# A change to a kernel

A Trainium2 kernel in Tile. Each change is traced through the code before it is run; then its result is given, and at the end why.

## The inputs

From the reference program:

~~~python
kernel_name = 'mk_xattn_ffn_d1_seqx_r4_f78b94'
~~~

The reference program's inputs, by name, type and shape:

~~~text
x: float32 [4, 512, 256]
ctx_1024: float32 [4, 1024, 256]
mask_BxS2_ik0: int32 [4, 1024]
L0_xattn_w_q: float32 [256, 256]
L0_xattn_w_k: float32 [256, 256]
L0_xattn_w_v: float32 [256, 256]
L0_xattn_w_o: float32 [256, 256]
L0_ffn_ln1_weight: float32 [256]
L0_ffn_ln1_bias: float32 [256]
L0_ffn_ln2_weight: float32 [256]
L0_ffn_ln2_bias: float32 [256]
L0_ffn_qkv_weight: float32 [384, 256]
L0_ffn_proj_weight: float32 [256, 256]
L0_ffn_router_weight: float32 [8, 256]
L0_ffn_moe_w1: float32 [8, 256, 512]
L0_ffn_moe_w2: float32 [8, 512, 256]
~~~

## The kernel

This version passes the check below. Parts that the changes do not touch are left out, as marked.

~~~python
from contextlib import ExitStack
import concourse.bass as bass
import concourse.tile as tile
from concourse import mybir
from concourse._compat import with_exitstack
F32 = mybir.dt.float32
I32 = mybir.dt.int32
AF = mybir.ActivationFunctionType
ALU = mybir.AluOpType
AX = mybir.AxisListType
PSUM = bass.MemoryType.PSUM
ENGINE = mybir.EngineType
P = 128
B, S, SK, D = 4, 512, 1024, 256
H, DK, KVH, REP = 16, 16, 4, 4
E, F = 8, 512
NQT = S // P
NKC = SK // P
NC = H // 4
KC = D // P
M = B * NC
EPS = 1e-5
SCALE = 0.25
MASKED = -40000.0
AHEAD = 10
FEW = 0.5
PAIRED = 8 * M - AHEAD
VRING = 12
KRING = 3
ROW = D + E + 1
TOKENS = B * S
FAR = 1.0e6
FIRST, SECOND = 9, 17
SHARED = 2 * E * KC * F + FIRST * ROW + 2 * D + 2 * S + 3 * D
LISTS = (FIRST, SECOND - FIRST, 39 - SECOND)
ORDERED = {ENGINE.PE, ENGINE.Activation, ENGINE.DVE, ENGINE.Pool, ENGINE.SP}
C_ROPE = 0
C_FOLD = C_ROPE + SK
C_ID = C_FOLD + P
C_DEN = C_ID + P
C_SPREAD = C_DEN + NC * H
C_KROWS = C_SPREAD + NC * P
C_QROW = C_KROWS + P
C_MAXROW = C_QROW + P
C_RANK = C_MAXROW + P
C_END = C_RANK + E
class Plan:
    VECTOR = 2.0
    def __init__(self):
        self.pieces = []
    def add(
        self, cost, first, last, f, *args, behind=None, lag=1, also=None, vector=0, slack=0
    ):
        waits = [(n, l) for n, l in ((behind, lag), (also, 1)) if n is not None]
        self.pieces.append([cost, first, last, f, args, waits, None, vector, slack])
        return len(self.pieces) - 1
    def chain(self, first, last, pieces, behind=None, other=()):
        slack = last - first - sum(p[1] for p in pieces)
        at = first
        chain = []
        for n, (cost, lag, vector, f, args) in enumerate(pieces):
            at += lag
            behind = self.add(
                cost,
                at,
                at + max(slack * (n + 1) // len(pieces), 0),
                f,
                *args,
                behind=behind,
                lag=lag,
                also=other[min(n + 3, len(other) - 1)] if other else None,
                vector=vector,
            )
            chain.append(behind)
        return chain
    def spread(self, start, end):
        steps = {T: [] for T in range(start, end)}
        left = sorted(range(len(self.pieces)), key=lambda n: (self.pieces[n][2], n))
        for T in range(start, end):
            rate, total = 0.0, 0.0
            for n in left:
                total += self.pieces[n][0]
                rate = max(rate, total / max(self.pieces[n][2] - T + 1, 1))
            taken = taken_vector = 0.0
            for n in list(left):
                cost, first, last, f, args, waits, _, vector, _ = self.pieces[n]
                done = [(self.pieces[k][6], lag) for k, lag in waits]
                if first > T or not all(d is not None and d + lag <= T for d, lag in done):
                    continue
                if last > T and cost and taken and taken + cost / 2 > rate:
                    continue
                if last > T and vector and taken_vector + vector > self.VECTOR:
                    continue
                self.pieces[n][6] = T
                left.remove(n)
                taken += cost
                taken_vector += vector
        assert not left, [self.pieces[n] for n in left]
        self.cost = self.level(start, end)
        for n in sorted(range(len(self.pieces)), key=lambda n: (self.pieces[n][2], n)):
            steps[self.pieces[n][6]].append(tuple(self.pieces[n][3:5]))
        return steps
    @staticmethod
    def length(T, cost, vector):
        if T < 0:
            return 0.1 * (cost + vector)
        own, vectors = (3.3, 2.5) if T < PAIRED else (2.2, 0.0)
        tensor = max(own + cost, 4.0 + 0.2 * cost if T < PAIRED else 0.0)
        late = max(vectors + vector - tensor, 0.0)
        return tensor + 0.7 * late + 0.1 * cost**2 + 0.05 * vector**2
    def level(self, start, end):
        cost, vector = dict.fromkeys(range(start, end), 0.0), dict.fromkeys(range(start, end), 0.0)
        follow = {n: [] for n in range(len(self.pieces))}
        for n, piece in enumerate(self.pieces):
            cost[piece[6]] += piece[0]
            vector[piece[6]] += piece[7]
            for k, lag in piece[5]:
                follow[k].append((n, lag))
        def change(T, sign, piece):
            c, v = sign * piece[0], sign * piece[7]
            return self.length(T, cost[T] + c, vector[T] + v) - self.length(T, cost[T], vector[T])
        moved = True
        while moved:
            moved = False
            for n, piece in enumerate(self.pieces):
                at = piece[6]
                low = max([piece[1], start] + [self.pieces[k][6] + lag for k, lag in piece[5]])
                high = min([piece[2] + piece[8], end - 1] + [self.pieces[k][6] - lag for k, lag in follow[n]])
                gain = -change(at, -1, piece)
                for T in range(low, high + 1):
                    if T != at and change(T, 1, piece) < gain - 0.01:
                        gain, piece[6] = change(T, 1, piece), T
                if piece[6] != at:
                    moved = True
                    for T, sign in ((at, -1), (piece[6], 1)):
                        cost[T] += sign * piece[0]
                        vector[T] += sign * piece[7]
        return cost
@with_exitstack
def kernel_body(
    ctx: ExitStack,
    tc: tile.TileContext,
    x: bass.AP,
    ctxT: bass.AP,
    mask: bass.AP,
    wq: bass.AP,
    wk: bass.AP,
# ... lines 148 to 160 left out
):
    nc = tc.nc
    keep = ctx.enter_context(tc.tile_pool(name="keep", bufs=1))
    k2 = ctx.enter_context(tc.tile_pool(name="k2", bufs=2))
    k3 = ctx.enter_context(tc.tile_pool(name="k3", bufs=3))
    psw = ctx.enter_context(tc.tile_pool(name="psw", bufs=4, space=PSUM))
    pss = ctx.enter_context(tc.tile_pool(name="pss", bufs=3, space=PSUM))
    pso = ctx.enter_context(tc.tile_pool(name="pso", bufs=1, space=PSUM))
    ahead = [False]
    def bank(name, maxima=False):
        if ahead[0] and not maxima:
            return pss.tile([P, 512], F32, tag="s", name=name)
        return psw.tile([P, 512], F32, tag="w", name=name)
    ident = keep.tile([P, P], F32, name="ident")
    rank = keep.tile([P, E], F32, name="rank")
    xt = keep.tile([P, B, NQT, D], F32, name="xt")
    wo_sb = keep.tile([P, KC, D], F32, name="wo_sb")
    qkv_sb = keep.tile([P, KC, 384], F32, name="qkv_sb")
    proj_sb = keep.tile([P, KC, D], F32, name="proj_sb")
    router_sb = keep.tile([P, KC, E], F32, name="router_sb")
    ln_sb = keep.tile([P, 4, KC], F32, name="ln_sb")
    power = keep.tile([P, 1], F32, name="power")
    shared = keep.tile([P, SHARED], F32, name="shared")
    given = [0]
    def part(n, size):
        at = [given[0] + size * i for i in range(n)]
        given[0] += n * size
        return [shared[:, a : a + size] for a in at]
    WEIGHTS = E * KC * F
    SLOT = H * 2 * DK
# ... lines 191 to 208 left out
    def turn(ring):
        n = turns[id(ring)] = turns.get(id(ring), -1) + 1
        return ring[n % len(ring)]
    nc.gpsimd.memset(power, -0.5)
    def power_of(v, n, tag, name):
        r = k2.tile([P, n], F32, tag=f"r{tag}", name=f"r{name}")
        nc.gpsimd.tensor_tensor(r, v, power.to_broadcast([P, n]), ALU.pow)
        return r
    def newton(v, r, n, tag, name):
        s = k2.tile([P, n], F32, tag=f"s{tag}", name=f"s{name}")
        nc.vector.scalar_tensor_tensor(s, v, -0.5, r, ALU.mult, ALU.mult)
        nc.vector.tensor_tensor(s, s, r, ALU.mult)
        nc.vector.scalar_tensor_tensor(r, s, 1.5, r, ALU.add, ALU.mult)
    def statistics(src, n, tag, name):
        st = k2.tile([P, n, 6], F32, tag=f"st{tag}", name=f"st{name}")
        mv = k2.tile([P, n, 2], F32, tag=f"mv{tag}", name=f"mv{name}")
        for i in range(n):
            nc.vector.bn_stats(st[:, i, :], src(i))
            nc.vector.bn_aggr(mv[:, i, :], st[:, i, :])
        return mv
# ... lines 229 to 247 left out
    def wide(name, tag="wide", bufs=2):
        return k2.tile([P, KC, 2 * P], F32, tag=tag, name=name, bufs=bufs)
    def numbers(name, pattern, base, per_partition=0):
        n = 1
        for _, count in pattern:
            n *= count
        i = k2.tile([P, 64], I32, tag="numbers", name=f"{name}_i", bufs=1)
        nc.gpsimd.iota(i[:, 0:n], pattern=pattern, base=base, channel_multiplier=per_partition)
        f = keep.tile([P, n], F32, name=name)
        nc.gpsimd.tensor_copy(f, i[:, 0:n])
        return f
# ... lines 259 to 261 left out
    def prepare():
        token = named["token"] = numbers("token", [[P, B * NQT]], 0, 1)
        zeros = named["zeros"] = keep.tile([P, ROW], F32, name="zeros")
        nc.gpsimd.memset(zeros, 0.0)
        nc.gpsimd.tensor_copy(zeros[:, ROW - 1 : ROW], token[:, 0:1])
        ones = named["ones"] = keep.tile([P, P], F32, name="ones")
        nc.gpsimd.memset(ones, 1.0)
        before = named["before"] = keep.tile([P, P], F32, name="before")
# ... lines 270 to 276 left out
        base = named["base"] = keep.tile([P, E], F32, name="base")
        nc.gpsimd.tensor_copy(base, base0)
        earlier = named["earlier"] = keep.tile([P, E, E], F32, name="earlier")
# ... lines 280 to 285 left out
    def fill(e):
        filled.append(
            nc.sync.dma_start(
                out=table[e * TOKENS : (e + 1) * TOKENS, :].rearrange("(k p) w -> p k w", p=P),
                in_=named["zeros"].unsqueeze(1).to_broadcast([P, TOKENS // P, ROW]),
            )
        )
    def after(inst, others):
        for o in others:
            tc.add_manual_dep(
                inst.ins,
                o.ins.name,
                mybir.DependencyInfo(mybir.DependencyClass.Sync, mybir.DependencyReason.DATA),
                reason="rows of a table",
            )
    keys, values = {}, {}
    HALF = 2 * H
    def norms_of(b, h):
        n = f"n{b}_{h}"
        mv = statistics(lambda i: xt[:, b, 2 * h + i, :], 2, "n", n)
        v = k2.tile([P, 2, 2], F32, tag="vn", name=f"v{n}")
        nc.vector.tensor_scalar(v[:, 0, :], mv[:, :, 1], EPS, None, ALU.add)
        nc.vector.reciprocal(v[:, 1, :], v[:, 0, :])
        nc.vector.tensor_tensor(v[:, 1, :], v[:, 1, :], mv[:, :, 1], ALU.mult)
        nc.vector.tensor_scalar(v[:, 1, :], v[:, 1, :], EPS, None, ALU.add)
        flat = v.rearrange("p a t -> p (a t)")
        return mv, flat, power_of(flat, 4, "n", n)
    def norms_end(b, h, mv, flat, r):
        n = f"{b}_{h}"
        newton(flat, r, 4, "n", f"n{n}")
        both = k2.tile([P, 2], F32, tag="both", name=f"both{n}")
        back = k2.tile([P, 2], F32, tag="back", name=f"back{n}")
        minus = k2.tile([P, 2], F32, tag="minus2", name=f"minus2{n}")
        nc.vector.tensor_tensor(both, r[:, 0:2], r[:, 2:4], ALU.mult)
        nc.vector.tensor_tensor(back, flat[:, 2:4], r[:, 2:4], ALU.mult)
        nc.vector.scalar_tensor_tensor(minus, mv[:, :, 0], -1.0, both, ALU.mult, ALU.mult)
        return both, back, minus
    late = {}
    def products_of(name, b):
        if b < B - 1:
            return k2.tile([P, B - 1, HALF, DK], F32, tag="pr", name=name, bufs=1)
        return late["pool"].tile([P, B, HALF, DK], F32, tag="prlast", name=name, bufs=2)
    def half(b, h):
        n = f"{b}_{h}"
        last = b == B - 1
        mv, *rest = norms_of(b, h)
        yield "D1.7 G1.1"
        both, back, minus = norms_end(b, h, mv, *rest)
        t0 = 2 * h
        if last:
            yield "D1.1!"
        hn = k2.tile([P, 2, D], F32, tag="hn", name=f"hn{n}")
        for i in range(2):
            src = xt[:, b, t0 + i, :]
            of = slice(i, i + 1)
            if last:
                nc.scalar.activation(
                    hn[:, i, :], src, AF.Identity, bias=minus[:, of], scale=both[:, of]
                )
            else:
                nc.vector.tensor_scalar(
                    hn[:, i, :], src, mv[:, i, 0:1], both[:, of], ALU.subtract, ALU.mult
                )
        yield "A1.2!"
        hT = wide(f"hT{n}")
        transposed(hT, lambda i: hn[:, i, :], f"psh{n}", 0)
        yield "P0.5 A1.1!"
        if h == 0:
            keys[b] = keep.tile([P, NQT, KVH * DK], F32, tag=f"keys{b}", name=f"keys{b}")
            values[b] = keep.tile([P, NQT, KVH * DK], F32, tag=f"values{b}", name=f"values{b}")
        q = k2.tile([P, 2, D], F32, tag="q", name=f"q{n}", bufs=1)
        for i in range(2):
            ps = bank(f"psq{n}_{i}")
            for c in range(KC):
                nc.tensor.matmul(
                    ps[:, :384],
                    hT[:, c, i * P : (i + 1) * P],
                    qkv_sb[:, c, :],
                    start=(c == 0),
                    stop=(c == KC - 1),
                )
            nc.scalar.copy(q[:, i, :], ps[:, :D])
            copy = nc.scalar.copy if last else nc.vector.tensor_copy
            copy(keys[b][:, t0 + i, :], ps[:, D : D + KVH * DK])
            copy(values[b][:, t0 + i, :], ps[:, D + KVH * DK : 384])
            yield "P1.3 A0.9!"
        def of_batch(kv, j):
            return (
                kv[j][:, t0 : t0 + 2, :]
                .rearrange("p t (k d) -> p (t k) d", d=DK)
                .unsqueeze(2)
                .to_broadcast([P, 2 * KVH, REP, DK])
            )
        def grouped(x):
            return x.rearrange("p (k r) d -> p k r d", r=REP)
        if b == 0:
            yield
            yield
            yield
            at = k2.tile([P, HALF, DK], F32, tag="at", name=f"at{n}", bufs=1)
            nc.gpsimd.tensor_copy(grouped(at), of_batch(values, 0))
            yield
        else:
            def engine(j):
                return nc.vector if last and j % 2 else nc.gpsimd
            pr = products_of(f"pr{n}", b)
            for j in range(b + 1):
                engine(j).tensor_tensor(
                    grouped(pr[:, j]),
                    grouped(q.rearrange("p i (h d) -> p (i h) d", d=DK)),
                    of_batch(keys, j),
                    ALU.mult,
                )
            yield "D1.5|G2.4"
            sc = k2.tile([P, B, HALF], F32, tag="sc", name=f"sc{n}")[:, 0 : b + 1, :]
            top = k2.tile([P, HALF], F32, tag="top", name=f"top{n}")
            by_head = sc.rearrange("p j n -> p n j")
            over = [P, b + 1, HALF]
            nc.vector.tensor_reduce(sc, pr[:, 0 : b + 1], AX.X, ALU.add)
            nc.vector.tensor_reduce(top, by_head, AX.X, ALU.max)
            nc.vector.tensor_tensor(sc, sc, top.unsqueeze(1).to_broadcast(over), ALU.subtract)
            if last:
                yield "D3!"
            nc.scalar.activation(sc, sc, AF.Exp, scale=SCALE)
            yield "A2.9"
            nc.vector.tensor_reduce(top, by_head, AX.X, ALU.add)
            nc.vector.reciprocal(top, top)
            nc.vector.tensor_tensor(sc, sc, top.unsqueeze(1).to_broadcast(over), ALU.mult)
            yield "D1"
            at = k2.tile([P, HALF, DK], F32, tag="at", name=f"at{n}", bufs=1)
            pr = products_of(f"pv{n}", b)
            for j in range(b + 1):
                engine(j).tensor_tensor(
                    grouped(pr[:, j] if j or last else at),
                    of_batch(values, j),
                    sc[:, j, :]
                    .rearrange("p (k r) -> p k r", r=REP)
                    .unsqueeze(3)
                    .to_broadcast([P, 2 * KVH, REP, DK]),
                    ALU.mult,
                )
            if last:
                yield "D1.5|G2.4"
                nc.vector.tensor_reduce(
                    at.rearrange("p n d -> p (n d)"),
                    pr.rearrange("p j n d -> p (n d) j"),
                    AX.X,
                    ALU.add,
                )
            for j in range(1, 1 if last else b + 1):
                (nc.vector if b == 2 else nc.gpsimd).tensor_tensor(at, at, pr[:, j], ALU.add)
            yield "D2.2!"
        aT = wide(f"aT{n}")
        rows_of = at.rearrange("p (i h) d -> p i (h d)", i=2)
        transposed(aT, lambda i: rows_of[:, i, :], f"psa{n}")
        yield "P0.5 A0.6!"
        h2 = k2.tile([P, 2, D], F32, tag="h2", name=f"h2{n}", bufs=1)
        for i in range(2):
            ps = bank(f"psp{n}_{i}")
            for c in range(KC):
                nc.tensor.matmul(
                    ps[:, 0:D],
                    aT[:, c, i * P : (i + 1) * P],
                    proj_sb[:, c, :],
                    start=(c == 0),
                    stop=(c == KC - 1),
                )
            nc.vector.scalar_tensor_tensor(
                h2[:, i, :], hn[:, i, :], back[:, i : i + 1], ps[:, 0:D], ALU.mult, ALU.add
            )
            yield "P0.9 D0.5"
        mv2 = statistics(lambda i: h2[:, i, :], 2, "m", f"m{n}")
        v = k2.tile([P, 2], F32, tag="vm", name=f"vm{n}")
        nc.vector.tensor_scalar(v, mv2[:, :, 1], EPS, None, ALU.add)
        r = power_of(v, 2, "m", f"m{n}")
        nc.gpsimd.tensor_tensor(xt[:, b, t0 : t0 + 2, :], xt[:, b, t0 : t0 + 2, :], h2, ALU.add)
        nc.sync.dma_start(
            out=out[b].rearrange("(t p) d -> p t d", p=P)[:, t0 : t0 + 2, :],
            in_=xt[:, b, t0 : t0 + 2, :],
        )
        yield "D1.4 G0.7"
        newton(v, r, 2, "m", f"m{n}")
        rows = k2.tile([P, 2, ROW], F32, tag="rows", name=f"rows{n}")
        for i in range(2):
            nc.vector.tensor_scalar(
                rows[:, i, 0:D], h2[:, i, :], mv2[:, i, 0:1], r[:, i : i + 1], ALU.subtract, ALU.mult
            )
        yield "D1.4!"
        xT = wide(f"xT{n}")
        transposed(xT, lambda i: rows[:, i, :], f"psx{n}", 2)
        yield "P0.5 A1.1!"
        ps = bank(f"psl{n}")
        for i in range(2):
            for c in range(KC):
                nc.tensor.matmul(
                    ps[:, i * E : (i + 1) * E],
                    xT[:, c, i * P : (i + 1) * P],
                    router_sb[:, c, :],
                    start=(c == 0),
                    stop=(c == KC - 1),
                )
        small = [P, 2, E]
        lg = k2.tile(small, F32, tag="lg", name=f"lg{n}")
        m = k2.tile([P, 2, 1], F32, tag="m", name=f"m{n}")
        lgs = ps[:, 0 : 2 * E].rearrange("p (i e) -> p i e", e=E)
        nc.vector.tensor_reduce(m, lgs, AX.X, ALU.max)
        nc.vector.tensor_tensor(lg, lgs, m.to_broadcast(small), ALU.subtract)
        if last:
            yield "P1 D0.4!"
        nc.scalar.activation(lg, lg, AF.Exp)
        yield "A2.8"
        nc.vector.tensor_reduce(m, lg, AX.X, ALU.add)
        nc.vector.reciprocal(m, m)
        nc.vector.tensor_tensor(lg, lg, m.to_broadcast(small), ALU.mult)
        cand = k2.tile(small, F32, tag="cand", name=f"cand{n}")
        left = k2.tile(small, F32, tag="left", name=f"left{n}")
        ranks = rank.unsqueeze(1).to_broadcast(small)
        picks = k2.tile([P, 2, 2, E], F32, tag="picks", name=f"picks{n}")
        def largest(dst, src):
            nc.vector.tensor_reduce(m, src, AX.X, ALU.max)
            nc.vector.tensor_tensor(cand, src, m.to_broadcast(small), ALU.is_equal)
            nc.vector.tensor_tensor(cand, cand, ranks, ALU.mult)
            nc.vector.tensor_reduce(m, cand, AX.X, ALU.max)
            nc.vector.tensor_tensor(dst, cand, m.to_broadcast(small), ALU.is_equal)
        largest(picks[:, 0], lg)
        yield "D1.7"
        nc.vector.scalar_tensor_tensor(left, picks[:, 0], -2.0, lg, ALU.mult, ALU.add)
        largest(picks[:, 1], left)
        chosen = k2.tile(small, F32, tag="chosen", name=f"chosen{n}")
        nc.vector.tensor_tensor(chosen, picks[:, 0], picks[:, 1], ALU.add)
        nc.vector.tensor_tensor(rows[:, :, D : D + E], lg, chosen, ALU.mult)
        token = named["token"]
        nc.gpsimd.tensor_copy(rows[:, :, D + E], token[:, NQT * b + t0 : NQT * b + t0 + 2])
        yield "D1.6 G0.2!"
        base, before, ones = named["base"], named["before"], named["ones"]
        ps = bank(f"psr{n}")
        nc.tensor.matmul(ps[:, 0:E], before, chosen[:, 0, :], start=True, stop=True)
        nc.tensor.matmul(ps[:, E : 2 * E], before, chosen[:, 1, :], start=True, stop=False)
        nc.tensor.matmul(ps[:, E : 2 * E], ones, chosen[:, 0, :], start=False, stop=True)
        for i in range(2):
            nc.tensor.matmul(
                ps[:, 2 * E : 3 * E], ones, chosen[:, i, :], start=(i == 0), stop=(i == 1)
            )
        place = k2.tile(small, F32, tag="place", name=f"place{n}")
        nc.vector.tensor_tensor(
            place,
            ps[:, 0 : 2 * E].rearrange("p (i e) -> p i e", e=E),
            base.unsqueeze(1).to_broadcast(small),
            ALU.add,
        )
        nc.vector.tensor_tensor(base, ps[:, 2 * E : 3 * E], base, ALU.add)
        nc.vector.tensor_tensor(
            picks, picks, place.unsqueeze(1).to_broadcast([P, 2, 2, E]), ALU.mult
        )
        pos = k2.tile([P, 2, 2], F32, tag="pos", name=f"pos{n}")
        nc.vector.tensor_reduce(pos, picks, AX.X, ALU.add)
        index = k2.tile([P, 2, 2], I32, tag="index", name=f"index{n}")
        nc.vector.tensor_copy(index, pos)
        if b == 0 and h == 0:
            index_of_pads = pads(chosen, place)
        yield "P1.1 D1"
        if b == 0 and h == 0:
            for i in range(2):
                source = products_of(f"padrows{i}", 0)[:, 0].rearrange("p n d -> p (n d)")[:, 0:ROW]
                nc.gpsimd.memset(source, 0.0)
                nc.gpsimd.tensor_copy(source[:, ROW - 1 : ROW], token[:, i : i + 1])
                for e in range(E):
                    scatter(index_of_pads[:, i, e : e + 1], source, padded, "pads")
                    if len(padded) == 1:
                        after(padded[0], filled)
                    if e % 4 == 3:
                        yield
        for i in range(2):
            for k in range(2):
                scatter(index[:, k, i : i + 1], rows[:, i, :], scattered, "rows")
                if len(scattered) == 1:
                    after(scattered[0], padded + filled)
            yield "G2.6"
    def scatter(index, rows, group, name):
        inst = nc.gpsimd.indirect_dma_start(
            out=table,
            out_offset=bass.IndirectOffsetOnAxis(ap=index, axis=0),
            in_=rows,
            in_offset=None,
            bounds_check=E * TOKENS - 1,
            oob_is_err=False,
        )
        tc.declare_no_dep(inst.ins, group=name, reason="each writes rows of its own")
        tc.add_to_no_dep_group(name, inst.ins)
        group.append(inst)
    def pads(chosen, place):
        small = [P, 2, E]
        spot = k2.tile(small, F32, tag="spot", name="spot", bufs=1)
        big = k2.tile(small, F32, tag="big", name="big", bufs=1)
        first = k2.tile(small, F32, tag="first", name="first", bufs=1)
        flat = named["base0"].unsqueeze(1).to_broadcast(small)
        pad0 = named["pad0"].rearrange("p (i e) -> p i e", e=E)
        nc.vector.tensor_tensor(first, place, flat, ALU.subtract)
        nc.vector.tensor_tensor(first, first, pad0, ALU.add)
        nc.vector.tensor_tensor(spot, first, flat, ALU.is_lt)
        nc.vector.tensor_tensor(big, spot, chosen, ALU.add)
        nc.vector.scalar_tensor_tensor(first, big, FAR, first, ALU.mult, ALU.add)
        index = k2.tile(small, I32, tag="pads", name="pads", bufs=1)
        nc.vector.tensor_copy(index, first)
        return index
    PARTS = [
        (0, 1, 1.7), (0, 2, 1.9), (0.45, 1, 0), (1.3, 1, 0.4), (1.3, 1, 0.4), (0, 1, 0), (0, 2, 1.8),
        (0, 1, 0.8), (0, 1, 0), (0.45, 2, 0), (0.86, 1, 0.5), (0.86, 1, 0.5), (0, 1, 1.4),
        (0, 2, 1.3), (0.45, 1, 0), (0.9, 1, 0.4), (0, 1, 1.7), (0, 1, 1.6), (1.1, 1, 1), (0, 1, 0),
        (0, 1, 0),
    ]
    PADS = [(0, 1, 0), (0, 2, 0), (0, 2, 0), (0, 2, 0)]
    def cumulated(pool, counts, name):
        pairs = pool.tile([P, E, E], F32, tag="pairs", name=f"pairs{name}")
        nc.vector.tensor_tensor(
            pairs, named["earlier"], counts.unsqueeze(1).to_broadcast([P, E, E]), ALU.mult
        )
        excl = pool.tile([P, E], F32, tag="excl", name=f"excl{name}")
        incl = pool.tile([P, E], F32, tag="incl", name=f"incl{name}")
        nc.vector.tensor_reduce(excl, pairs, AX.X, ALU.add)
        nc.vector.tensor_tensor(incl, excl, counts, ALU.add)
        return excl, incl
    done = keep.tile([P, E], F32, name="done")
    nc.vector.memset(done, 0.0)
    planned = {}
    def plan_list(pool, T, name, last):
        base, base0, count = named["base"], named["base0"], named["count"]
        n = pool.tile([P, E], F32, tag=f"ln{name}", name=f"ln{name}")
        nc.vector.tensor_tensor(n, base, base0, ALU.subtract)
        if last:
            nc.vector.tensor_scalar(n, n, float(P - 1), None, ALU.add)
        ge = k2.tile([P, E, TOKENS // P], F32, tag="sc", name=f"ge{name}")
        over = [P, E, TOKENS // P]
        nc.vector.tensor_tensor(
            ge,
            n.unsqueeze(2).to_broadcast(over),
            named["full"].unsqueeze(1).to_broadcast(over),
            ALU.is_ge,
        )
        nc.vector.tensor_reduce(n, ge, AX.X, ALU.add)
        nc.vector.tensor_tensor(n, n, done, ALU.subtract)
        excl, incl = cumulated(pool, n, name)
        yield "D1.7"
        end = pool.tile([P, 1], F32, tag=f"lend{name}", name=f"lend{name}")
        nc.vector.tensor_scalar(end, incl[:, E - 1 : E], -1.0, None, ALU.add)
        which = pool.tile([P, T], F32, tag=f"which{T}", name=f"which{name}")
        nc.vector.tensor_scalar(which, count[:, 0:T], end, None, ALU.min)
        past = pool.tile([P, T, E + 1], F32, tag=f"past{T}", name=f"past{name}")
        over = [P, T, E]
        nc.vector.memset(past[:, :, 0:1], 1.0)
        nc.vector.tensor_tensor(
            past[:, :, 1:],
            incl.unsqueeze(1).to_broadcast(over),
            which.unsqueeze(2).to_broadcast(over),
            ALU.is_le,
        )
        hot = pool.tile([P, T, E], F32, tag=f"hot{T}", name=f"hot{name}")
        nc.vector.tensor_tensor(hot, past[:, :, 0:E], past[:, :, 1:], ALU.subtract)
        v = pool.tile([P, E], F32, tag=f"lv{name}", name=f"lv{name}")
        nc.vector.tensor_tensor(v, done, excl, ALU.subtract)
        nc.vector.scalar_tensor_tensor(v, v, float(P), base0, ALU.mult, ALU.add)
        if not last:
            step = pool.tile([P, E], F32, tag=f"lstep{name}", name=f"lstep{name}")
            nc.vector.tensor_scalar(step, excl, -1.0, float(T), ALU.mult, ALU.add)
            nc.vector.tensor_scalar(step, step, 0.0, None, ALU.max)
            nc.vector.tensor_tensor(step, step, n, ALU.min)
            nc.vector.tensor_tensor(done, done, step, ALU.add)
        yield "D2.2"
        sums = pool.tile([P, 2, T], F32, tag=f"sums{T}", name=f"sums{name}")
        temp = pool.tile([P, T, E], F32, tag=f"temp{T}", name=f"temp{name}")
        nc.vector.tensor_tensor(temp, hot, v.unsqueeze(1).to_broadcast(over), ALU.mult)
        nc.vector.tensor_reduce(sums[:, 0, :], temp, AX.X, ALU.add)
        nc.vector.scalar_tensor_tensor(
            sums[:, 0, :], which, float(P), sums[:, 0, :], ALU.mult, ALU.add
        )
        nc.vector.tensor_reduce(sums[:, 1, :], past[:, :, 1:], AX.X, ALU.add)
        nc.vector.tensor_scalar(sums[:, 1, :], sums[:, 1, :], float(KC * F), None, ALU.mult)
        at = pool.tile([P, 2, T], I32, tag=f"list{T}", name=f"list{name}")
        nc.vector.tensor_copy(at, sums)
        if last:
            valid = pool.tile([P, T], F32, tag="valid", name=f"valid{name}")
            nc.vector.tensor_scalar(valid, count[:, 0:T], end, None, ALU.is_le)
            nc.vector.tensor_tensor(hot, hot, valid.unsqueeze(2).to_broadcast(over), ALU.mult)
        planned[name] = hot, at
        yield "D1.8"
    tiles, lists, gate, number = [], {}, {}, {}
    def memory_of(name, what, shape, kind):
        return (keep if name == "a" else late["pool"]).tile(
            shape, kind, tag=f"{what}{name}", name=f"{what}{name}"
        )
    def load_list(name, T, memory):
        hot, at = planned["c" if name == "d" else name]
# ... lines 678 to 691 left out
    def gates(name, i0, i1):
        rows, hot = lists[name]
        of = slice(i0, i1)
        g8 = k2.tile([P, 9, E], F32, tag="g8", name=f"g8{name}{i0}", bufs=1)[:, 0 : i1 - i0, :]
        nc.vector.tensor_tensor(g8, rows[:, of, D : D + E], hot[:, of, :], ALU.mult)
        nc.vector.tensor_reduce(gate[name][:, of, 0], g8, AX.X, ALU.add)
        nc.vector.tensor_copy(number[name][:, of, 0], rows[:, of, D + E])
    def load_weights(e):
        n = KC * F
        for w_sb, source, width in ((w1_sb, moe_w1, F), (w2_sb, moe_w2, D)):
            nc.sync.dma_start(
                out=w_sb[:, e * n : (e + 1) * n].rearrange("p (c f) -> p c f", f=width),
                in_=source[e].rearrange("(c p) f -> p c f", p=P),
            )
    tc_order = tc.manual_schedule(engines=ORDERED)
    ctx.enter_context(tc_order)
    on, onT, oraw = {}, {}, {}
    def divide(m):
        b, g = divmod(m, NC)
        if g == 0:
            on[b] = keep.tile([P, NQT, D], F32, tag="on", name=f"on{b}")
# ... lines 713 to 718 left out
        rec = k2.tile([P, NQT, 4], F32, tag="rec", name=f"rec{m}")
# ... lines 720 to 726 left out
    def transpose_o(b, h):
        onT[b, h] = wide(f"onT{b}_{h}", "onT", 1)
        transposed(onT[b, h], lambda i: on[b][:, 2 * h + i, :], f"pso{b}_{h}")
    def project_o(b, t):
        h, i = divmod(t, 2)
        ps = bank(f"psp{b}_{t}")
        for c in range(KC):
            nc.tensor.matmul(
                ps[:, 0:D],
                onT[b, h][:, c, i * P : (i + 1) * P],
                wo_sb[:, c, :],
                start=(c == 0),
                stop=(c == KC - 1),
            )
        nc.vector.tensor_tensor(xt[:, b, t, :], ps[:, 0:D], xt[:, b, t, :], ALU.add)
    halves = {(b, h): half(b, h) for b in range(B) for h in range(2)}
    with ExitStack() as actx:
        a1 = actx.enter_context(tc.tile_pool(name="a1", bufs=1))
        a2 = actx.enter_context(tc.tile_pool(name="a2", bufs=2))
        wk_sb, wq_sb, wv_sb = (w.rearrange("p (c m) -> p c m", c=KC) for w in w_ring)
        mask_sb = xn_all[0 : B * NKC, 0:P].bitcast(I32)
        kT = [
            kT_even.rearrange("p (g m) -> p g m", g=NC),
            a1.tile([P, NC, SK], F32, name="kT_odd"),
# ... lines 751 to 755 left out
        def load_ctx(b, h):
            ctx_sb[b, h] = turn(ctx_ring).rearrange("p (c s) -> p c s", c=KC)
            nc.sync.dma_start(
                out=ctx_sb[b, h],
                in_=ctxT[b].rearrange("(c p) s -> p c s", p=P)[:, :, h * 512 : (h + 1) * 512],
            )
# ... lines 762 to 782 left out
        def heads(x):
            return x.rearrange("p (h d) -> p h d", d=2 * DK)
        vaug_first = a1.tile([P, NKC, SLOT], F32, name="vaug")
# ... lines 786 to 798 left out
        kept = a1.tile([P, B * NKC], F32, name="kept")
        nc.vector.tensor_copy(kept, ps[:, 0 : B * NKC])
        lost = a1.tile([P, B * NKC], F32, name="lost")
# ... lines 802 to 814 left out
            def over(x):
                return x.unsqueeze(1).to_broadcast([P, H, x.shape[-1]])
# ... lines 817 to 826 left out
        def mask_batch(b):
            kfac[b] = turn(kfac_ring).rearrange("p (k d) -> p k d", d=2 * DK)
            nc.gpsimd.tensor_tensor(
                kfac[b],
                fac,
                kept[:, b * NKC : (b + 1) * NKC].unsqueeze(2).to_broadcast([P, NKC, 2 * DK]),
                ALU.mult,
            )
        def context(b, kc, c):
            h, i = divmod(kc, 4)
            return ctx_sb[b, h][:, c, i * P : (i + 1) * P]
        def unpaired(w, c):
            return w[:, c].rearrange("p g (j s d) -> p (g j) s d", s=2, d=DK)[:, :, 0, :]
# ... lines 840 to 860 left out
        def transpose_k(b, kc):
            ps = bank(f"pskt{b}_{kc}")
            spot = spots[kc] if b == 0 else kaug[(b * NKC + kc) % KRING]
            for g in range(NC):
                nc.tensor.transpose(
                    ps[:, g * P : (g + 1) * P],
                    spot[:, 4 * g : 4 * g + 4, :].rearrange("p j d -> p (j d)"),
                    ident,
                )
            nc.scalar.copy(
                kT[b % 2][:, :, kc * P : (kc + 1) * P], ps.rearrange("p (g m) -> p g m", m=P)
            )
# ... lines 873 to 886 left out
        def statistics_x(b, h):
            n = f"x{b}_{h}"
            mv = statistics(lambda i: xt[:, b, 2 * h + i, :], 2, "x", n)
            v = k2.tile([P, 2], F32, tag="vx", name=f"v{n}")
            minus = k2.tile([P, 2], F32, tag="minus", name=f"minus{n}")
            nc.vector.tensor_scalar(v, mv[:, :, 1], EPS, None, ALU.add)
            nc.vector.tensor_scalar(minus, mv[:, :, 0], -1.0, None, ALU.mult)
            xstat[b, h] = minus, v, power_of(v, 2, "x", n)
# ... lines 895 to 908 left out
        def transpose_x(b, h):
            xnT[b, h] = xnT_all.rearrange("p (c m) -> p c m", c=KC)
            transposed(xnT[b, h], lambda i: xn[b, h][:, i, :], f"psx{b}_{h}")
# ... lines 912 to 929 left out
        def transpose_q(m, with_maximum):
            b, g = divmod(m, NC)
            name = f"qt{1 + with_maximum}_{m}"
            q = a2.tile([P, S], F32, tag="q2", name=name) if with_maximum else turn(q1_ring)
# ... lines 934 to 945 left out
        def maximum(m, c, j):
            b, g = divmod(m, NC)
            t, h = divmod(c, 2) if m else (c % NQT, c // NQT)
            if m not in mx:
                mx[m] = a2.tile([P, NQT, 4, 2], F32, tag="mx", name=f"mx{m}")
# ... lines 951 to 960 left out
        def maxima_done(m):
            b, g = divmod(m, NC)
            nc.vector.tensor_reduce(
                qaug[b % 2][:, :, 4 * g : 4 * g + 4, DK], mx[m], AX.X, ALU.max, negate=True
            )
        def numerators(m, kc, j, own=True):
# ... lines 967 to 969 left out
            ps = pss.tile([P, 512], F32, tag="s", name=name) if own else bank(name)
# ... lines 971 to 977 left out
            ex[m, kc, j] = a2.tile([P, S], F32, tag="ex", name=f"ex{m}_{kc}_{j}", bufs=8)
            nc.scalar.activation(ex[m, kc, j], ps, AF.Exp, scale=SCALE)
        def products(m, kc, first, end):
            b, g = divmod(m, NC)
            if kc == 0 and first == 0:
                av[m] = pso.tile([P, S], F32, tag="av", name=f"av{m}")
# ... lines 984 to 993 left out
            if kc == NKC - 1 and end == S:
                oraw[m] = k2.tile([P, S], F32, tag="oraw", name=f"oraw{m}", bufs=1)
                nc.scalar.copy(oraw[m], av[m])
        def compact(dst, src):
            for c in range(KC):
                nc.gpsimd.tensor_copy(
                    dst[:, c].rearrange("p (h d) -> p h d", d=DK), unpaired(src, c)
                )
        plan = Plan()
        START, END = -AHEAD, 8 * M + 1
# ... lines 1004 to 1010 left out
        for b in range(B):
            first = 32 * b - 32
            if b:
                turned, projected = [], []
                for kc in range(NKC):
                    p = plan.add(
                        0.86,
                        first + (6 if kc > 3 else 1),
                        first + 4 + 11 * kc // 5,
                        project_k,
                        b,
                        kc,
                        behind=projected[-1] if kc else None,
                        also=turned[kc - KRING] if kc >= KRING else None,
                        slack=15 - 11 * kc // 5,
                    )
                    projected.append(p)
                    turned.append(
                        plan.add(
                            0.45,
                            first,
                            first + 6 + 11 * kc // 5,
                            transpose_k,
                            b,
                            kc,
                            behind=p,
                            lag=2,
                            slack=15 - 11 * kc // 5,
                        )
                    )
                q = x = None
                for h in range(2):
                    p = plan.add(0, first + 1, first + 3 + 3 * h, statistics_x, b, h, vector=1.4)
                    p = plan.add(
                        0,
                        first + 4,
                        first + 10 + 3 * h,
                        normalize_x,
                        b,
                        h,
                        behind=p,
                        lag=2,
                        also=x,
                        vector=0.5,
                    )
                    x = p = plan.add(
                        0.45, first, first + 12 + 3 * h, transpose_x, b, h, behind=p, lag=2, also=q
                    )
                    for t in (2 * h, 2 * h + 1):
                        q = p = queries[b] = plan.add(
                            0.86, first, first + 13 + 3 * h + t % 2, project_q, b, t, behind=p
                        )
            v = None
            for kc in range(NKC):
                start = 32 * b - 10 + kc if kc >= 4 else kc if b == 1 else 32 * b - 34 + kc
                start = max(start, START + 1)
                last = min(32 * b + kc - 2, 8 * M - 31)
                v = p = plan.add(0.86, start, last, project_v, b, kc, behind=v, lag=0)
                k = projected[kc] if b else None
                if kc == 3 and b + 1 < B:
                    plan.add(0, start, 32 * b + 2, load_ctx, b + 1, 1, behind=p, lag=0, also=k)
                if kc == 7 and b + 2 < B:
                    plan.add(0, start, 32 * b + 6, load_ctx, b + 2, 0, behind=p, lag=0, also=k)
            if b == B - 1:
                continue
            p = divided[b * NC + NC - 1]
            for h in range(2):
                q = plan.add(0.45, 32 * b + 34, 32 * b + 36 + h, transpose_o, b, h, behind=p)
                for t in (2 * h, 2 * h + 1):
                    p = plan.add(
                        0.86, 32 * b + 35, 32 * b + 38 + h, project_o, b, t, behind=q, vector=0.4
                    )
            for h in range(2):
                start = 32 * b + (40 if b < 2 else 38) + 4 * h
                parts = PARTS[:-2] + PADS + PARTS[-2:] if b + h == 0 else PARTS
                if b == 2:
                    parts = parts[: -1 - 5 * h]
                parts = [(cost, lag, vector, next, (halves[b, h], None)) for cost, lag, vector in parts]
                last = start + (28, 34, 0)[b] if b < 2 else END - 2 + h
                chain = plan.chain(start, last, parts, behind=p, other=chain)
                p = None
            if b == 1:
                lists_due = chain[-1]
        for m in range(M):
            if m:
                plan.add(
                    0.45,
                    8 * m - AHEAD - 7,
                    8 * m - AHEAD - 1,
                    transpose_q,
                    m,
                    False,
                    behind=queries.get(m // NC),
                    lag=2,
                )
            plan.add(0.45, 8 * m - 2, 8 * m - 2, transpose_q, m, True, vector=0.7)
        plan.add(0, START, START, load_ctx, 1, 0)
        plan.add(0, START + 7, START + 7, prepare)
        for e in range(E):
            plan.add(0, 2 + 5 * e, 2 + 5 * e, fill, e)
        first_list = plan_list(keep, FIRST, "a", False)
        p = lists_due
        for n in range(3):
            p = plan.add(0, START, END - 10, next, first_list, None, behind=p, vector=1.8)
        p = plan.add(0, 8 * M - 8, END - 2, load_list, "a", FIRST, rows_a, behind=p)
        for e in range(E):
            plan.add(0, 8 * M - 30 + 2 * e, 8 * M - 29 + 2 * e, load_weights, e)
        steps = plan.spread(START, END)
        nc.gpsimd.memset(qaug[0][:, :, :, DK:], 0.0)
        nc.gpsimd.memset(qaug[0][:, :, :, DK + 1 : DK + 2], 1.0)
        for v in vaug[0:NKC]:
            nc.gpsimd.memset(v[:, :, DK:], 1.0)
        for kc in range(3):
            project_k(0, kc)
            if kc == 0:
                for h in range(2):
                    statistics_x(0, h)
        transpose_k(0, 0)
        normalize_x(0, 0)
        project_k(0, 3)
        transpose_x(0, 0)
        transpose_k(0, 1)
        normalize_x(0, 1)
        project_q(0, 0)
        project_q(0, 1)
        transpose_x(0, 1)
        transpose_k(0, 2)
        project_q(0, 2)
        project_q(0, 3)
        transpose_k(0, 3)
        project_k(0, 4)
        project_k(0, 5)
        transpose_q(0, False)
        def others_memory():
            compact(wk_sb, wkp)
            compact(wq_sb, wqp)
            for v in vaug[NKC:]:
                nc.gpsimd.memset(v[:, :, DK:], 1.0)
            nc.gpsimd.memset(qaug[1][:, :, :, DK:], 0.0)
            nc.gpsimd.memset(qaug[1][:, :, :, DK + 1 : DK + 2], 1.0)
        for T, work in enumerate(
            (
                ((project_k, 0, 6),),
                ((transpose_k, 0, 4), (project_k, 0, 7)),
                ((transpose_k, 0, 5),),
                ((transpose_k, 0, 6), (transpose_k, 0, 7), (others_memory,)),
            ),
            START,
        ):
            steps[T][0:0] = [(f, args) for f, *args in work]
        for T in range(START, END):
            ahead[0] = T < 0
            n, kc = divmod(T, 8)
            m, c = divmod(T + AHEAD, 8)
            if m >= M:
# ... lines 1166 to 1188 left out
    epool = ctx.enter_context(tc.tile_pool(name="experts", bufs=1))
# ... lines 1190 to 1205 left out
    def expert_up(k, c):
        if c == 0:
            weights_of[k] = nc.tensor.value_load(tiles[k][3], min_val=0, max_val=(E - 1) * KC * F)
            ps_of[k] = pss.tile([P, F], F32, tag="s", name=f"psu{k}")
# ... lines 1210 to 1219 left out
    def expert_h(k):
        ps = pss.tile([P, F], F32, tag="s", name=f"psg{k}")
        for f in range(F // P):
            nc.tensor.transpose(ps[:, f * P : (f + 1) * P], h_of[k][:, f * P : (f + 1) * P], ident)
        nc.scalar.copy(h_of[k], ps)
    def expert_down(k, c):
        if c == 0:
            ps_of[k] = pso.tile([P, 512], F32, tag="av", name=f"psy{k}")[:, 0:D]
# ... lines 1228 to 1237 left out
        name, i, _, _ = tiles[k]
# ... lines 1239 to 1249 left out
    ENDS = {"a": (FIRST,), "b": (LISTS[1],), "c": (2, FIRST), "d": (5, LISTS[2] - FIRST)}
    def second():
        yield from halves[2, 0]
        yield from halves[2, 1]
        yield from plan_list(epool, LISTS[1], "b", False)
        load_list("b", LISTS[1], epool.tile([P, LISTS[1] * ROW], F32, name="rows_b"))
    def third():
        divide(M - 1)
        yield "A0.7 P0.5 D0.8!"
        for h in range(2):
            transpose_o(B - 1, h)
            yield "P0.5 A0.6!"
            for t in (2 * h, 2 * h + 1):
                project_o(B - 1, t)
            yield "P1.7 D0.5!"
            begin(halves[B - 1, h], "c")
    def last_list():
        yield from plan_list(epool, LISTS[2], "c", True)
        load_list("c", FIRST, rows_a)
        rest = LISTS[2] - FIRST
        load_list("d", rest, epool.tile([P, rest * ROW], F32, name="rows_d"))
    clock = dict.fromkeys("PADG", 0.0)
    HOP, EARLY = 0.15, 2.5
    going = {}
    def passed(work):
        at = clock["P"]
        for together in work.rstrip("!").split():
            ends = []
            for item in together.split("|"):
                clock[item[0]] = max(clock[item[0]], at) + float(item[1:])
                ends.append(clock[item[0]])
            at = max(ends) + HOP
        return at if work.endswith("!") else at - EARLY
    def begin(work, name=None):
        going[work] = clock["P"], name
    def others():
        for work in list(going):
            while work in going and going[work][0] <= clock["P"]:
                name = going[work][1]
                done = next(work, None)
                if done is None:
                    del going[work]
                    if name == "c" and not any(n == "c" for _, n in going.values()):
                        begin(last_list())
                else:
                    going[work] = passed(done), name
    PIECES = (
# ... lines 1297 to 1306 left out
    n = 0
    while going or n < len(tiles) + 3:
        if n < len(tiles) or not going:
            for behind, piece, args, work in PIECES:
                k = n - behind
                if not 0 <= k < len(tiles):
                    continue
                piece(k, *args)
# ... lines 1315 to 1321 left out
        else:
            clock["P"] = min(at for at, _ in going.values())
            others()
def _constants():
# ... lines 1326 to 1347 left out
def _paired(w):
    import numpy as np
    v = w.reshape(NC, 4, DK // 2, 2, D)
    return np.ascontiguousarray(
        np.stack([v, v[:, :, :, ::-1]], 2).reshape(NC, P, D).transpose(2, 0, 1)
    )
# ... lines 1354 to 1377 left out
def kernel(**inputs):
# ... lines 1379 to 1383 left out
    for name, a in _laid_out(inputs).items():
        a = np.ascontiguousarray(a)
        arrays[f"in_{name}_dram"] = a
        args.append(
            nc.dram_tensor(
# ... lines 1389 to 1391 left out
    args.append(nc.dram_tensor("out_0_dram", (B, S, D), F32, kind="ExternalOutput").ap())
# ... lines 1393 to 1397 left out
~~~

## The check

Each version is built for the chip and then run in the instruction-level simulator with its race detector on. The run must end, and the outputs must be finite and agree with the reference within bounds. A version can fail by a data race, a semaphore race, a deadlock, NaN or inf, wrong values, a read of memory that it has not written, or a refusal by the build. The simulator fills memory that was never written with NaN and refuses most reads of bytes that still belong to an earlier tile. Tile gives a tile its slot at its first write; tiles of one tag take their slots in the order in which the code first writes them, while other ready work may be reordered; a deadlock over slots is found when the kernel is built.

## Change 1, to the kernel above

~~~diff
--- before.py
+++ after.py
@@ -379,9 +379,8 @@
         def grouped(x):
             return x.rearrange("p (k r) d -> p k r d", r=REP)
         if b == 0:
-            yield
-            yield
-            yield
+            for _ in range(4):
+                yield
             at = k2.tile([P, HALF, DK], F32, tag="at", name=f"at{n}", bufs=1)
             nc.gpsimd.tensor_copy(grouped(at), of_batch(values, 0))
             yield
@@ -404,8 +403,7 @@
             nc.vector.tensor_reduce(sc, pr[:, 0 : b + 1], AX.X, ALU.add)
             nc.vector.tensor_reduce(top, by_head, AX.X, ALU.max)
             nc.vector.tensor_tensor(sc, sc, top.unsqueeze(1).to_broadcast(over), ALU.subtract)
-            if last:
-                yield "D3!"
+            yield "D3!"
             nc.scalar.activation(sc, sc, AF.Exp, scale=SCALE)
             yield "A2.9"
             nc.vector.tensor_reduce(top, by_head, AX.X, ALU.add)
@@ -490,8 +488,7 @@
         lgs = ps[:, 0 : 2 * E].rearrange("p (i e) -> p i e", e=E)
         nc.vector.tensor_reduce(m, lgs, AX.X, ALU.max)
         nc.vector.tensor_tensor(lg, lgs, m.to_broadcast(small), ALU.subtract)
-        if last:
-            yield "P1 D0.4!"
+        yield "P1 D0.4!"
         nc.scalar.activation(lg, lg, AF.Exp)
         yield "A2.8"
         nc.vector.tensor_reduce(m, lg, AX.X, ALU.add)
@@ -590,8 +587,8 @@
         return index
     PARTS = [
         (0, 1, 1.7), (0, 2, 1.9), (0.45, 1, 0), (1.3, 1, 0.4), (1.3, 1, 0.4), (0, 1, 0), (0, 2, 1.8),
-        (0, 1, 0.8), (0, 1, 0), (0.45, 2, 0), (0.86, 1, 0.5), (0.86, 1, 0.5), (0, 1, 1.4),
-        (0, 2, 1.3), (0.45, 1, 0), (0.9, 1, 0.4), (0, 1, 1.7), (0, 1, 1.6), (1.1, 1, 1), (0, 1, 0),
+        (0, 1, 0), (0, 1, 0.8), (0, 1, 0), (0.45, 2, 0), (0.86, 1, 0.5), (0.86, 1, 0.5), (0, 1, 1.4),
+        (0, 2, 1.3), (0.45, 1, 0), (0.9, 1, 0.4), (0, 1, 0), (0, 1, 1.7), (0, 1, 1.6), (1.1, 1, 1), (0, 1, 0),
         (0, 1, 0),
     ]
     PADS = [(0, 1, 0), (0, 2, 0), (0, 2, 0), (0, 2, 0)]
@@ -1084,9 +1081,9 @@
                 start = 32 * b + (40 if b < 2 else 38) + 4 * h
                 parts = PARTS[:-2] + PADS + PARTS[-2:] if b + h == 0 else PARTS
                 if b == 2:
-                    parts = parts[: -1 - 5 * h]
+                    parts = parts[: -3 - 5 * h]
                 parts = [(cost, lag, vector, next, (halves[b, h], None)) for cost, lag, vector in parts]
-                last = start + (28, 34, 0)[b] if b < 2 else END - 2 + h
+                last = start + (28, 34, 0)[b] if b < 2 else END - 1
                 chain = plan.chain(start, last, parts, behind=p, other=chain)
                 p = None
             if b == 1:
~~~

### Trace

1. The hunks in order.
   - `half`, b == 0: four bare yields before `at` instead of three.
   - `half`, b > 0: `yield "D3!"` now always splits the score reductions from the Exp (`pr`, `sc`, `top`).
   - Router: `yield "P1 D0.4!"` now always splits `lg` from its Exp (`lg`, `m`, a `bank` tile).
   - `PARTS`: two `(0, 1, 0)` entries are added.
   - b == 2: `parts[: -3 - 5 * h]`, and `last` becomes `END - 1` for both halves.
   No operand, shape, semaphore or tag changes. What changes is where chunks fall in the planned order.

2. Does the number of yields match `PARTS`? An old half with b = 1 yields once each after norms, hn and hT, twice for q, 4 times in attention, once after aT, twice for h2, then statistics, rows, xT, Exp, first pick, second pick and places, then twice for scatters: 21. Old `PARTS` has 7+6+7+1 = 21. The new half yields 23 times and the new list has 7+7+8+1 = 23. For b = 0 the attention part gives 4+1 = 5 yields, also 23 in all, plus 4 for the pads. The counts agree.

3. Do the costs sit at the right chunks? New index 5 writes `pr`, 6 (1.8) reduces it, 7 (new) is the Exp, 8 (0.8) normalises, 9 writes `pv` and sums into `at`, and 10 (0.45) transposes. Index 16 is the router, 17 (new) its Exp, 18 the first pick, 20 the base update. Aligned.

4. Does the b = 2 cut leave work undone? h = 0 runs 23−3 = 20 chunks and h = 1 runs 23−8 = 15. `second()` resumes both with `yield from`, h = 0 first, so `base` is still updated in half order. The resumed yields are strings, so `next(work, None)` does not mistake one for the end. The Exps only move later, after the DVE writes they read. Nothing is lost here.

5. Can the plan place every piece? M = 16, END = 129. For b = 2, h = 0: start 102, lags over 20 chunks 20+4 = 24, so the last chunk starts at 126 and slack is 128−102−24 = 2. For h = 1: start 106, lags over 15 chunks 19, slack 3. Both fit before 129 if delays stay small. For b = 0, h = 0, 27 pieces with 34 lags exceed the 28 steps, but `max(..., 0)` only makes the dues tight.

6. Next, slots. `chain` makes piece n wait for `other[min(n + 3, ...)]` of the previous half with lag 1. Does that distance still protect the single-slot tags? `q` is written at index 3 and last read at 5; the next half's index 3 follows index 6, so it is safe. `at` goes from 9 to 10, and the next half's index 9 follows 12: safe. `h2` is written from index 11 and last used at the row write, 14; the following half's 11 follows 14: safe.

7. `products_of` returns tag `"pr"` with `bufs=1` for b < 3, used twice per half: `pr` (written at 5, read by the DVE reduce at 6) and `pv`. In the old plan `pv` was index 8, and the next half's index 5 waited for index 8 plus 1, so it came strictly after. Now `pv` is index 9, while the next half's index 5 still waits only for index 8. Can index 5 of b = 2, h = 1 (B5) precede index 9 of b = 2, h = 0 (A9)?

8. Times, with d the delay that A0 may take from `project_o`. A's cumulative lags give A3 = 107, A4 = 108, A5 = 109, A6 = 111, A7 = 112, A8 = 113, A9 = 114, each plus d. Slack 2 over 20 pieces gives due = first up to index 8, so `spread` cannot defer these on cost or vector load (`last > T` is false).
   B0 waits for A3: 108+d. B1 = 110+d, B2 = 111+d, B3 = max(112, A6+1 = 112)+d, B4 = max(113, A7+1 = 113)+d, B5 = max(114, A8+1 = 114)+d. B's dues are 107, 109, 110, 111 and 113 for indices 0 to 4, so these are due on arrival as well. A9 and B5 therefore land on the same step.

9. Does `level` separate them? Both have cost 0 and vector 0, so `change` is 0 and `change(T, 1, piece) < gain - 0.01` is never true. They stay tied.

10. Within a step, pieces are appended in order of `(self.pieces[n][2], n)`. A9's due is 114 + 2·10//20 = 115. B5's due is 113 + 3·6//15 = 114. B5 is traced before A9.

11. Follow the machine. `manual_schedule(engines=ORDERED)` covers Pool and DVE, so the traced order is the engine order. At that step Pool first runs B5's multiplications, giving B's `pr` the single slot. Then Pool reaches A9: j = 0 writes `at`, and j = 1 makes the first write of A's `pv`, needing the same slot. That slot is freed only after B6's `nc.vector.tensor_reduce(sc, pr[:, 0 : b + 1], ...)`.
   B6 has lag 2, so it is traced at least two steps later. A9 itself puts DVE work ahead of it: `(nc.vector if b == 2 else nc.gpsimd).tensor_tensor(at, at, pr[:, j], ALU.add)` with b = 2. Those adds wait for Pool's `pv`; Pool waits for B6; B6 is behind the adds on DVE. The Trainium skill's PSUM page states that the VectorE queue is strict FIFO, so B6 cannot overtake. The cycle closes.

12. Does the same happen at b = 1? A9's due is 84+3 = 87 and B5's is 83+1 = 84, so a tie would again put B5 first. There the adds are on Pool, so a stall would need some other DVE piece that waits on Pool. The b = 2 pair needs none.

13. Remaining places. `padrows` also uses `"pr"`, but the pads are planned to start by about step 72 and b = 1 writes `pr` from 79 on, so they stay apart. The router's `bank` tile is consumed before the new yield, so its PSUM slot does not cross the split. The bodies of `transposed`, `divide` and `load_list` are left out; the cycle does not rest on them.

14. The forecast is a slot deadlock over tag `"pr"`: B5 takes the only slot before A9's `pv`, and A9's DVE adds stand in front of the reduce that would free it. The build should find it before any value is computed. No other fault was found ahead of it. The residual doubt is an unseen delay that would break the tie between A9 and B5.

Verdict before the run: it deadlocks (chance of passing: 6 in 100).

### Result

The version deadlocked.

~~~text
DeadlockException: Deadlock detected!
Tile pv2_0_6384 (needed by I-6386, InstTensorTensor from kernel.py::416) is waiting for a slot of tag 'pr' of pool 'k2' (bufs=1); all of that tag's slots are held by pr2_1_6379.
Tile psd13_6444 (needed by I-6445, InstMatmult from kernel.py::712) is waiting for a slot of tag 'w' of pool 'psw' (bufs=4); all of that tag's slots are held by psm15_7_0_6407, psm15_7_1_6425, psm15_7_2_6414, psm15_7_3_6432.
If the tiles on a line above must be live at the same time, raise bufs= for their tag or give some of them another tag.
  line 1390, in kernel: with tile.TileContext(nc) as tc:
~~~

## Trying a fix

Steps 7 to 11 found this fault. `pv2_0_6384` at kernel.py::416 waits for the only `pr` slot, held by `pr2_1_6379`; `psd13_6444`, waiting on four `psm15` tiles in `psw`, is likely the same stall reaching TensorE. The repair tried here is to place A9 before B5 and leave room before `END`.

~~~diff
--- before.py
+++ after.py
@@ -69,5 +69,5 @@
                 behind=behind,
                 lag=lag,
-                also=other[min(n + 3, len(other) - 1)] if other else None,
+                also=other[min(n + 4, len(other) - 1)] if other else None,
                 vector=vector,
             )
@@ -1082,5 +1082,5 @@
                 parts = PARTS[:-2] + PADS + PARTS[-2:] if b + h == 0 else PARTS
                 if b == 2:
-                    parts = parts[: -3 - 5 * h]
+                    parts = parts[: -3 - 6 * h]
                 parts = [(cost, lag, vector, next, (halves[b, h], None)) for cost, lag, vector in parts]
                 last = start + (28, 34, 0)[b] if b < 2 else END - 1
~~~

With `n + 4`, B5 waits for A9 plus one step, and `level` keeps that lag, so `pv` takes the slot first. B14 would land at 127+d of at most 128, so the cut leaves it to `second()`; B13 then lands at 125+d and A19 still bounds d at 2. The row chunk now runs after the loop, holding `h2` and the `m` statistics longer, but well before batch 3 needs them. Left-out pieces and the moved plan are the remaining risk. Chance of passing: 82 in 100.

The patched version passed the check.

The run confirms that the patch cures the fault for the check; the patched version was not run on a chip. `n + 4` moves the chunk waited for by one at every index, save near the end of the list where `min` caps it, though index 5 was the one at fault. Every planned piece must be placed before `END`, but it is not proven that the cut is needed for that: B14 at 127+d fits while d is at most 1. The cut is a precaution against a delay that rests on left-out lines, was not tested alone, and leaves the row chunk to `second()`.

## Why change 1 failed

The rule comes from the code and the message: with `bufs=1` and the engine order fixed by `ORDERED`, the older half's `pv` must not be traced between the newer half's `pr` and the reduce that frees it, when DVE adds that wait for that `pv` stand ahead of that reduce. The patch meets this by tracing `pv` first. Before the change `pv` was chain index 8, so the `n + 3` wait of index 5 covered it. The added yield moved `pv` and left that distance as it was.

On a chip. The build stops while the instructions are being ordered, so no program exists and nothing reaches a chip.

The trace in hindsight. Steps 7 to 11 decided the case and hold. The message clears the residual doubt of step 14, since `pr2_1` does hold the slot that `pv2_0` needs. It agrees with step 12 in that the b = 1 halves are not the ones reported. The second waiting line, `psd13` on tag `w`, was not predicted. The delay d was left symbolic; it cancels in the tie between A9 and B5, but not in the room before `END`. The patched version restores the order, and the check found no further fault in its plan. The wider wait and the cut also move other pieces, so the pass does not speak for the unpatched plan.

To carry over. When a yield is added to interleaved generator halves, recount for each tag without slots enough for both halves which chunk now last allocates it. Check that the other half's first writer still waits for that chunk, and for the chunk of its tile's last use, rather than for the old index, or that the use which frees the slot cannot stand behind work that waits for it.
